# A change to a kernel

A Trainium2 kernel in Tile for eight cores. Each change is traced through the code before it is run; then its result is given, and at the end why.

## The inputs

From the reference program:

~~~python
kernel_name = 'mk_macaron_d1_jaxref_r8_1c05da'
_drawn_inputs = setup_float32
def setup_float32(seed: int=0):
    np.random.seed(seed)
    _w = jnp.asarray
    def _L0_attn_setup():
        import jax, jax.numpy as jnp
        import numpy as np
        LR = 0.001
        def _mlp(params, h):
            W1, b1, W2, b2 = params
            return jax.nn.silu(h @ W1 + b1) @ W2 + b2
        key = jax.random.key(0)
        ks = jax.random.split(key, 6)
        B, S, D = (8, 256, 128)
        sc = 1.0 / np.sqrt(D)
        x = jax.random.normal(ks[0], (B, S, D), dtype=jnp.float32)
        W_Q = jax.random.normal(ks[1], (D, D), dtype=jnp.float32) * sc
        W_KV = jax.random.normal(ks[2], (D, 2 * D), dtype=jnp.float32) * sc
        W1 = jax.random.normal(ks[3], (D, D), dtype=jnp.float32) * sc
        b1 = jnp.zeros((D,), dtype=jnp.float32)
        W2 = jax.random.normal(ks[4], (D, D), dtype=jnp.float32) * sc
        b2 = jnp.zeros((D,), dtype=jnp.float32)
        return {'x': x, 'W_Q': W_Q, 'W_KV': W_KV, 'W1': W1, 'b1': b1, 'W2': W2, 'b2': b2}
    _L0_attn_in = _L0_attn_setup()
    def _L0_ffn_setup():
        import jax, jax.numpy as jnp
        import numpy as np
        TOP_K = 2
        def _mlp(x, w_fc, w_proj):
            return jnp.square(jax.nn.relu(x @ w_fc.T)) @ w_proj.T
        key = jax.random.key(0)
        ks = jax.random.split(key, 6)
        B, S, D, E = (4, 256, 128, 8)
        d_ff = 4 * D
        x = jax.random.normal(ks[0], (B, S, D), dtype=jnp.float32)
        router_w = jax.random.normal(ks[1], (E, D), dtype=jnp.float32) * 0.02
        w_fc = jax.random.normal(ks[2], (E, d_ff, D), dtype=jnp.float32) * 0.02
        w_proj = jax.random.normal(ks[3], (E, D, d_ff), dtype=jnp.float32) * 0.02
        shared_fc = jax.random.normal(ks[4], (d_ff, D), dtype=jnp.float32) * 0.02
        shared_proj = jax.random.normal(ks[5], (D, d_ff), dtype=jnp.float32) * 0.02
        return {'x': x, 'router_w': router_w, 'w_fc': w_fc, 'w_proj': w_proj, 'shared_fc': shared_fc, 'shared_proj': shared_proj}
    _L0_ffn_in = _L0_ffn_setup()
    _d = {'L0_attn_x': _L0_attn_in['x'], 'L0_attn_W_Q': _L0_attn_in['W_Q'], 'L0_attn_W_KV': _L0_attn_in['W_KV'], 'L0_attn_W1': _L0_attn_in['W1'], 'L0_attn_b1': _L0_attn_in['b1'], 'L0_attn_W2': _L0_attn_in['W2'], 'L0_attn_b2': _L0_attn_in['b2'], 'L0_ffn_router_w': _L0_ffn_in['router_w'], 'L0_ffn_w_fc': _L0_ffn_in['w_fc'], 'L0_ffn_w_proj': _L0_ffn_in['w_proj'], 'L0_ffn_shared_fc': _L0_ffn_in['shared_fc'], 'L0_ffn_shared_proj': _L0_ffn_in['shared_proj']}
    _x0 = _d['L0_attn_x']
    _d['L0_attn_x'] = jax.random.normal(jax.random.fold_in(jax.random.key(0), 1), (2, 1024, 128), dtype=_x0.dtype)
    del _x0
    return _d
def setup_float32(seed=0):
    import zlib
    import numpy as np
    out = dict(_drawn_inputs(seed))
    spreads = {'L0_attn_b1': (0.0, 0.1), 'L0_attn_b2': (0.0, 0.1)}
    factors = {'L0_attn_W_KV': 4.576,
     'L0_ffn_router_w': 3.979,
     'L0_ffn_w_fc': 3.785,
     'L0_ffn_w_proj': 3.454}
    for name, (base, spread) in spreads.items():
        noise = np.random.default_rng([zlib.crc32(name.encode()), seed]).standard_normal(out[name].shape)
        drawn = base * np.exp(spread * noise) if base else spread * noise
        out[name] = jnp.asarray(drawn.astype(out[name].dtype))
    for name, factor in factors.items():
        out[name] = (out[name] * factor).astype(out[name].dtype)
    return out
def setup_inputs():
    return {k: jnp.asarray(v).astype(jnp.bfloat16) for k, v in setup_float32(0).items()}
~~~

## The kernel

This version passes the check below. Parts that the changes do not touch are left out, as marked.

~~~python
import concourse.bass as bass
import concourse.tile as tile
from concourse import mybir
F32 = mybir.dt.float32
BF = mybir.dt.bfloat16
H16 = mybir.dt.float16
ALU = mybir.AluOpType
ACT = mybir.ActivationFunctionType
AX = mybir.AxisListType
GROUP = [list(range(8))]
G = 0.001 * 2.0 / 256.0
NCH = 16
class Op:
    __slots__ = ("eng", "dur", "deps", "fn", "prio", "end", "succ", "nd", "seq", "kind", "rel")
class Sched:
    LAT = {"PE": 0.2, "ACT": 0.16, "DVE": 0.16, "POOL": 0.2}
    def __init__(self, rank):
        self.ops, self.last, self.rank = [], {}, rank
    def add(self, eng, dur, fn, reads=(), writes=(), allocs=(), tag="", rel=0.0):
        o = Op()
        o.eng, o.dur, o.fn, o.seq, o.rel = eng, dur, fn, len(self.ops), rel
        deps = set()
        for n in reads:
            deps.update(self.last[n][0])
        for n in allocs:
            w, r, _ = self.last.get(n, ([], [], None))
            deps.update(w)
            deps.update(r)
            self.last[n] = ([o], [], o)
        for n in writes:
            w, r, first = self.last.setdefault(n, ([], [], None))
            if first is not None:
                deps.add(first)
            deps.update(r)
            w.append(o)
        for n in reads:
            self.last[n][1].append(o)
        deps.discard(o)
        o.kind = " ".join([eng, *(n.split(".")[0] for n in (*allocs, *writes)), "<", *(n.split(".")[0] for n in reads), tag])
        o.deps = deps
        self.ops.append(o)
    def hop(self, a, b):
        return 0.0 if a.eng == b.eng == "PE" else self.LAT[a.eng]
    def plan(self):
        ops = self.ops
# ... lines 46 to 80 left out
    def emit(self, tc):
        with tc.manual_schedule(engines={mybir.EngineType.PE, mybir.EngineType.Activation,
                                         mybir.EngineType.DVE, mybir.EngineType.Pool}):
            for o in self.plan():
                o.fn()
RANK_SCAN = {
# ... lines 87 to 128 left out
RANK_A = {
# ... lines 130 to 161 left out
    "PE sm < n1 ": 4,
    "PE sm < xt rwt ": 1.6,
    "PE tp < ": 1.45,
    "PE y < h1 w1 ": 0.45,
    "POOL h1 < r ": 0.8,
    "POOL rs < rs ": 0.6,
}
RANK_B = {
    "ACT ex < ex ": 2.15,
    "ACT r < hp ": 1.2,
    "ACT xs < sm ": -1.3,
    "DVE acc0 < y cw acc0 ": 0.35,
    "DVE acc1 < y cw acc1 ": 0.65,
# ... lines 175 to 178 left out
    "DVE h1 < r ": -0.1,
    "DVE lm < sm ": -2.35,
    "DVE mk < ex mk ": -0.1,
    "DVE mk < lm mx0 mx1 ": 2.25,
    "DVE mv1 < st1 ": 0.15,
    "DVE mx0 < lm ": 1.45,
    "DVE mx1 < lm ": 2.7,
    "DVE n1 < x1 rs mv1 ": -0.2,
    "DVE rs < mv0 mv1 ": -0.6,
    "DVE st1 < x1 ": 0.75,
    "DVE x0 < ": 0.3,
    "DVE zz < ex ": 0.15,
    "PE sm < n0 ": 0.3,
    "PE sm < xt ": 0.75,
    "PE y < h1 ": 0.9,
    "POOL h1 < r ": -0.35,
    "POOL rs < rs ": -0.8,
}
WARM = {"a": 18, "z": 8, "g": 14, "b": 13}
def input_shard_spec():
    return {"L0_attn_x": (None, ("core_a", "core_b", "hbm"), None)}
def kernel(tc: tile.TileContext, ins: dict, outs: list) -> None:
    nc = tc.nc
    x = ins["L0_attn_x"]
    out = outs[0]
    V, S, P, T = nc.vector, nc.scalar, nc.gpsimd, nc.tensor
    with tc.sbuf_pool(name="const", bufs=1) as cp:
        x_in = cp.tile([128, 2, 128], BF, name="x_in")
        for b in range(2):
            (nc.sync if b == 0 else nc.scalar).dma_start(
                out=x_in[b * 64 : (b + 1) * 64, :, :],
                in_=x[b, :, :].rearrange("(p i) d -> p i d", i=2),
            )
        fcn = cp.tile([128, 9, 4, 128], BF, name="fcn")
        wpn = cp.tile([128, 9, 512], BF, name="wpn")
        nc.sync.dma_start(out=fcn[:, 8], in_=ins["L0_ffn_shared_fc"][:, :].rearrange("(p k) d -> p k d", k=4))
        nc.scalar.dma_start(out=wpn[:, 8], in_=ins["L0_ffn_shared_proj"][:, :])
        rw = cp.tile([8, 128], BF, name="rw")
        nc.scalar.dma_start(out=rw[:], in_=ins["L0_ffn_router_w"][:, :])
        for e in range(0, 8, 2):
            nc.sync.dma_start(
                out=fcn[:, e : e + 2],
                in_=ins["L0_ffn_w_fc"][e : e + 2, :, :].rearrange("e (p k) d -> p e k d", k=4),
            )
            nc.sync.dma_start(
                out=wpn[:, e : e + 2],
                in_=ins["L0_ffn_w_proj"][e : e + 2, :, :].rearrange("e d f -> d e f"),
            )
        wq = cp.tile([128, 128], BF, name="wq")
        wkv = cp.tile([128, 256], BF, name="wkv")
        w1n = cp.tile([128, 128], BF, name="w1n")
        w2n = cp.tile([128, 128], BF, name="w2n")
        brow = cp.tile([1, 2, 128], BF, name="brow")
        nc.sync.dma_start(out=wkv[:], in_=ins["L0_attn_W_KV"][:, :])
        nc.sync.dma_start(out=wq[:], in_=ins["L0_attn_W_Q"][:, :])
        nc.sync.dma_start(out=w1n[:], in_=ins["L0_attn_W1"][:, :])
        nc.sync.dma_start(out=w2n[:], in_=ins["L0_attn_W2"][:, :])
        nc.sync.dma_start(out=brow[:, 0, :], in_=ins["L0_attn_b1"][:].rearrange("(o d) -> o d", o=1))
        nc.sync.dma_start(out=brow[:, 1, :], in_=ins["L0_attn_b2"][:].rearrange("(o d) -> o d", o=1))
        maskgx = cp.tile([128, 256], F32, name="maskgx")
        maskg = cp.tile([128, 128], F32, name="maskg")
        idneg = cp.tile([128, 128], BF, name="idneg")
        onesneg = cp.tile([1, 128], BF, name="onesneg")
        ones16 = cp.tile([128, 128], H16, name="ones16")
        inv128 = cp.tile([128, 128], H16, name="inv128")
        id32 = cp.tile([128, 128], F32, name="id32")
        idb = cp.tile([128, 128], BF, name="idb")
        idh = cp.tile([128, 128], H16, name="idh")
        iw = [cp.tile([128, 512], H16, name=f"iw{i}") for i in range(2)]
        P.memset(id32[:], 1.0)
        P.affine_select(out=id32[:], in_=id32[:], compare_op=ALU.is_equal, fill=0.0, base=0,
                        pattern=[[1, 128]], channel_multiplier=-1)
        V.tensor_copy(idb[:], id32[:])
        V.tensor_copy(idh[:], id32[:])
        P.memset(maskgx[:], -0.5 * G)
        for g4 in range(4):
            P.affine_select(out=maskgx[g4 * 32 : (g4 + 1) * 32, 0:128], in_=maskgx[g4 * 32 : (g4 + 1) * 32, 0:128],
                            compare_op=ALU.is_gt, fill=0.0, base=-(g4 // 2),
                            pattern=[[1, 2], [0, 2], [2, 32]], channel_multiplier=-2)
        V.tensor_scalar(maskg[:], maskgx[:, 0:128], 2.0, None, op0=ALU.mult)
        V.tensor_scalar(idneg[:], id32[:], -1.0 / G, None, op0=ALU.mult)
        zero16 = cp.tile([128, 256], H16, name="zero16")
        junk = cp.tile([128, 1], F32, name="junk")
        jnk = cp.tile([128, 1], H16, name="jnk")
        V.memset(zero16[:], 0.0)
        V.memset(onesneg[:], -1.0 / G)
        V.memset(ones16[:], 1.0)
        V.memset(inv128[:], 1.0 / 128.0)
        mhalf = cp.tile([128, 2, 1], F32, name="mhalf")
        V.memset(mhalf[:], -0.5)
        for i in range(2):
            V.tensor_copy(iw[i][:, 0:128], idh[:])
        wt = cp.tile([128, 9, 8, 128], BF, name="wt")
        rwt = cp.tile([128, 8], F32, name="rwt")
        x1 = cp.tile([128, 2, 128], F32, name="x1")
        x2 = cp.tile([128, 2, 128], F32, name="x2")
        zt = cp.tile([128, 256], H16, name="zt")
        zq = cp.tile([128, 256], H16, name="zq")
        own = [cp.tile([128, 256], H16, name=f"own{i}") for i in range(4)]
        ktall, vall, kall, gall = (cp.tile([128, 16, 128], H16, name=f"all{i}") for i in range(4))
        qt = cp.tile([128, 256], H16, name="qt")
        ygat = cp.tile([128, 8, 256], BF, name="ygat")
        def warm(out, n):
            for _ in range(n):
                T.matmul(out, zero16[:, 0:128], zero16[:], start=True, stop=True, skip_group_check=True)
        def layernorm(s, sp, src, dst, tagp):
            st = sp.tile([128, 2, 6], F32, name=f"st{tagp}")
            mv = sp.tile([128, 2, 2], F32, name=f"mv{tagp}")
            rs = sp.tile([128, 2, 1], F32, name=f"rs{tagp}")
            for i in range(2):
                s.add("DVE", 0.2, lambda i=i: V.bn_stats(st[:, i, :], src[:, i, :]), reads=[f"x{i}"], allocs=[f"st{i}"])
            for i in range(2):
                s.add("DVE", 0.075, lambda i=i: V.bn_aggr(mv[:, i, :], st[:, i, :]), reads=[f"st{i}"], allocs=[f"mv{i}"])
            s.add("DVE", 0.07, lambda: V.tensor_scalar(rs[:], mv[:, :, 1:2], 1e-5, None, op0=ALU.add),
                  reads=["mv0", "mv1"], allocs=["rs"])
            s.add("POOL", 0.67, lambda: P.tensor_tensor(rs[:], rs[:], mhalf[:], op=ALU.pow), reads=["rs"], writes=["rs"])
            for i in range(2):
                s.add("DVE", 0.256, lambda i=i: V.tensor_scalar(dst[:, i, :], src[:, i, :], mv[:, i, 0:1], rs[:, i, :],
                                                                op0=ALU.subtract, op1=ALU.mult),
                      reads=[f"x{i}", "rs", f"mv{i}"], allocs=[f"n{i}"])
        def ffn(src, acc, dst, tagp, first):
            s = Sched(RANK_A if first else RANK_B)
            add = s.add
            MM = 0.066
            with tc.sbuf_pool(name=f"ffn{tagp}", bufs=1) as sp, tc.sbuf_pool(name=f"ffw{tagp}", bufs=4) as wp, \
                 tc.psum_pool(name=f"ffp{tagp}", bufs=1) as pp:
                t_ = {}
                add("ACT", 0.1, lambda: S.activation(junk[:], mhalf[:, 0, :], ACT.Exp))
                warm(pp.tile([128, 256], F32, tag="sm", bufs=1, name="warm")[:], WARM[tagp])
                NHP = 3 if first else 4
                ACT_W = (3, 7, 11, 15)
                POOL_SQ = (1, 3, 5, 7, 9, 11, 13, 15)
                NY = 2 if first else 3
                def sb(key, shape, dt, tag, bufs):
                    t_[key] = wp.tile(shape, dt, tag=tag, bufs=bufs, name=tag)
                    return t_[key]
                def ps(key, shape, dt, tag, bufs):
                    t_[key] = pp.tile(shape, dt, tag=tag, bufs=bufs, name=tag)
                    return t_[key]
                def mm(out, lhsT, rhs, start):
                    T.matmul(out, lhsT, rhs, start=start, stop=False, skip_group_check=True)
# ... lines 320 to 326 left out
                        def f(half=half):
                            tp = ps(("tp", n, half), [128, 4, 128], BF, "tp", 2)
                            for k in range(4):
                                w = wpn[:, e, k:512:4] if half else fcn[:, e, k, :]
                                T.transpose(tp[:, k, :], w, idb[:])
                        j = 2 * n + half
                        add("PE", 4 * MM, f, allocs=[f"tp.{j % 2}"], rel=rel)
                        def f(half=half):
                            V.tensor_copy(wt[:, e, 4 * half : 4 * half + 4], t_["tp", n, half][:])
                        def f2(half=half):
                            S.copy(wt[:, e, 4 * half : 4 * half + 4], t_["tp", n, half][:])
# ... lines 338 to 345 left out
                        def f(nb=nb, kk=kk):
                            hp = ps(("hp", nb), [128, 2, 256], F32, "hp", NHP)
                            for k in range(2):
                                mm(hp[:, k, :], wt[:, e, 2 * kk + k, :], xs16[:], k == 0)
                        add("PE", 4 * MM, f, reads=["xs", *([f"w0.{e}"] if first else [])], allocs=[f"hp.{nb % NHP}"])
                        def f(nb=nb, kk=kk):
                            r = sb(("r", nb), [128, 2, 256], H16, "r", 4)
                            S.activation(r[:], t_["hp", nb][:], ACT.Relu)
                        add("ACT", 0.478, f, reads=[f"hp.{nb % NHP}"], allocs=[f"r.{nb % 4}"])
                        pool = nb in POOL_SQ
                        def f(nb=nb, kk=kk, pool=pool):
                            if kk == 0:
                                sb(("h2", n), [128, 4, 256], H16, "h2", 4)
                            r = t_["r", nb]
                            (P if pool else V).tensor_tensor(t_["h2", n][:, 2 * kk : 2 * kk + 2, :], r[:], r[:], op=ALU.mult)
# ... lines 361 to 366 left out
                def proj(n):
                    e = order[n]
                    for kk in range(2):
                        def f(kk=kk):
                            if kk == 0:
                                ps(("y", n), [128, 2, 128], F32, "y", NY)
                            yp = t_["y", n]
                            for k in range(2 * kk, 2 * kk + 2):
                                for i in range(2):
                                    mm(yp[:, i, :], t_["h2", n][:, k, i * 128 : (i + 1) * 128], wt[:, e, 4 + k, :],
                                       k == 0 and i == 0)
                        rd = [f"h{kk}.{n % 4}", *([f"w1.{e}"] if first else [])]
                        if kk == 0:
                            add("PE", 4 * MM, f, reads=rd, allocs=[f"y.{n % NY}"])
                        else:
                            add("PE", 4 * MM, f, reads=rd, writes=[f"y.{n % NY}"])
                    if n == 0:
                        add("DVE", 0.335, lambda: V.scalar_tensor_tensor(acc[:], t_["y", 0][:], 32.0, src[:],
                                                                         op0=ALU.mult, op1=ALU.add),
                            reads=["y.0", "x0", "x1"], allocs=["acc0", "acc1"])
                        return
                    for i in range(2):
                        def f(i=i):
                            V.scalar_tensor_tensor((dst if n == 8 else acc)[:, i, :], t_["y", n][:, i, :],
                                                   cw[:, i, e : e + 1], acc[:, i, :], op0=ALU.mult, op1=ALU.add)
                        add("DVE", 0.26, f, reads=[f"y.{n % NY}", "cw", f"acc{i}"], writes=[f"acc{i}"])
                xn = sp.tile([128, 2, 128], F32, name=f"xn{tagp}")
                xt32 = sp.tile([128, 256], F32, name=f"xt32{tagp}")
                xs16 = sp.tile([128, 256], H16, name=f"xs16{tagp}")
                lm = sp.tile([128, 2, 16], F32, name=f"lm{tagp}")
                ex = sp.tile([128, 2, 16], F32, name=f"ex{tagp}")
                mk = sp.tile([128, 2, 8], F32, name=f"mk{tagp}")
                zz = sp.tile([128, 2, 1], F32, name=f"zz{tagp}")
                dn = sp.tile([128, 2, 1], F32, name=f"dn{tagp}")
                cw = sp.tile([128, 2, 8], F32, name=f"cw{tagp}")
                layernorm(s, sp, src, xn, tagp)
                def f():
                    xtp = ps("xtp", [128, 2, 128], F32, "sm", 1)
                    T.transpose(xtp[:, 0, :], xn[:, 0, :], id32[:])
# ... lines 406 to 411 left out
                if first:
                    prep_w(0)
                    def f():
                        rwp = ps("rwp", [128, 8], BF, "sm", 1)
                        T.transpose(rwp[:], rw[:], idb[:8, :8])
                    add("PE", 0.12, f, allocs=["sm"])
                    add("DVE", 0.075, lambda: V.tensor_copy(rwt[:], t_["rwp"][:]), reads=["sm"], allocs=["rwt"])
                def f():
                    lgp = ps("lgp", [128, 2, 8], F32, "sm", 1)
                    for i in range(2):
                        T.matmul(lgp[:, i, :], xt32[:, i * 128 : (i + 1) * 128], rwt[:], start=(i == 0), stop=True,
                                 skip_group_check=True)
                add("PE", 0.86, f, reads=["xt", *(["rwt"] if first else [])], allocs=["sm"])
                add("DVE", 0.08, lambda: V.tensor_copy(lm[:, :, 0:8], t_["lgp"][:]), reads=["sm"], allocs=["lm"])
                for i in range(2):
                    add("DVE", 0.077, lambda i=i: V.max(lm[:, i, 8:16], lm[:, i, 0:8]), reads=["lm"], allocs=[f"mx{i}"])
                add("DVE", 0.1, lambda: V.tensor_tensor(ex[:], lm[:], lm[:, :, 8:9].broadcast_to([128, 2, 16]), op=ALU.subtract),
                    reads=["lm", "mx0", "mx1"], allocs=["ex"])
                add("DVE", 0.085, lambda: V.tensor_tensor(mk[:], lm[:, :, 0:8], lm[:, :, 9:10].broadcast_to([128, 2, 8]), op=ALU.is_ge),
                    reads=["lm", "mx0", "mx1"], allocs=["mk"])
                add("ACT", 0.12, lambda: S.activation(ex[:], ex[:], ACT.Exp), reads=["ex"], writes=["ex"])
                add("DVE", 0.085, lambda: V.tensor_reduce(zz[:], ex[:, :, 0:8], axis=AX.X, op=ALU.add), reads=["ex"], allocs=["zz"])
                add("DVE", 0.07, lambda: V.tensor_tensor(dn[:], ex[:, :, 8:9], ex[:, :, 9:10], op=ALU.add), reads=["ex"], allocs=["dn"])
                add("DVE", 0.085, lambda: V.scalar_tensor_tensor(mk[:], ex[:, :, 0:8], 32.0, mk[:], op0=ALU.mult, op1=ALU.mult),
                    reads=["ex", "mk"], writes=["mk"])
                add("DVE", 0.07, lambda: V.scalar_tensor_tensor(dn[:], zz[:], 1e-9, dn[:], op0=ALU.mult, op1=ALU.max),
                    reads=["zz", "dn"], writes=["dn"])
                add("DVE", 0.07, lambda: V.reciprocal(dn[:], dn[:]), reads=["dn"], writes=["dn"], tag="r")
                add("DVE", 0.085, lambda: V.tensor_tensor(cw[:], mk[:], dn[:].broadcast_to([128, 2, 8]), op=ALU.mult),
                    reads=["mk", "dn"], allocs=["cw"])
                fc(0)
                for n in range(1, 9):
                    if first:
                        prep_w(n)
                    fc(n)
                    proj(n - 1)
                proj(8)
                s.emit(tc)
        ffn(x_in, x1, x1, "a", True)
        with tc.sbuf_pool(name="ss", bufs=2) as sp, tc.psum_pool(name="sps", bufs=1) as pp:
            aext = [cp.tile([128, 129], H16, name=f"aext{i}") for i in range(2)]
            for i in range(2):
                V.memset(aext[i][:, 128:129], 1.0)
            u = pp.tile([128, 512], F32, name="u")
            z16 = sp.tile([128, 2, 128], H16, name="z16")
            zs = Sched({})
            add = zs.add
            MM = 0.066
            t_ = {}
            def mm(out, lhsT, rhs, start=False):
                T.matmul(out, lhsT, rhs, start=start, stop=False, skip_group_check=True)
            def tl(key, shape, dt, tag, bufs=2):
                t_[key] = sp.tile(shape, dt, tag=tag, bufs=bufs, name=tag)
                return t_[key]
            def pt(key, shape, tag):
                t_[key] = pp.tile(shape, F32, tag=tag, bufs=1, name=tag)
                return t_[key]
            def w1_update(c):
                def f():
                    w = tl(("w1", c), [128, 256], H16, "w1")
                    S.activation(w[:], u[:, 0:256], ACT.Copy, scale=-0.5 * G)
                add("ACT", 0.264, f, reads=["u"], allocs=[f"w1.{c % 2}"])
            def b2_update(c, e1):
                if e1 is None:
                    def f():
                        q = pt(("bc", c), [128, 1], "sa")
                        mm(q[:], brow[:, 1, :], onesneg[:, 0:1], True)
                    add("PE", 0.03, f, allocs=["sa"])
                else:
                    def f():
                        q = pt(("bc", c), [128, 1], "sa")
                        mm(q[:], t_[e1][:], aext[1][:, 128:129], True)
                    add("PE", 0.03, f, reads=["e1"], allocs=["sa"], tag="b")
                def f():
                    b = tl(("b2", c), [128, 1], F32, "b2", 3)
                    if e1 is None:
                        V.tensor_scalar(b[:], t_["bc", c][:], -G, None, op0=ALU.mult)
                    else:
                        V.scalar_tensor_tensor(b[:], t_["bc", c][:], -G, t_["b2", c - 1][:], op0=ALU.mult, op1=ALU.add)
                add("DVE", 0.07, f, reads=["sa"], allocs=[f"b2.{c % 3}"])
            def w2_update(c):
                ix = iw[c % 2]
                add("DVE", 0.2, lambda: V.tensor_scalar(ix[:, 128:256], u[:, 256:384], -G, None, op0=ALU.mult),
                    reads=["u"], allocs=[f"iw.{c % 2}"])
                add("ACT", 0.158, lambda: S.activation(ix[:, 256:384], u[:, 384:512], ACT.Copy, scale=-G),
                    reads=["u"], allocs=[f"wy.{c % 2}"])
                def f():
                    w = pt(("wx", c), [128, 128], "sa")
                    mm(w[:], ix[:, 128:256], ix[:, 128:256], True)
                add("PE", MM, f, reads=[f"iw.{c % 2}"], allocs=["sa"])
                add("ACT", 0.158, lambda: S.copy(ix[:, 384:512], t_["wx", c][:]), reads=["sa"], allocs=[f"wz.{c % 2}"])
            def pre_g(c):
                def f():
                    gp = pt(("gp", c), [128, 128], "sa")
                    mm(gp[:], ktall[:, max(c - 1, 0), :], ktall[:, c, :], True)
                add("PE", MM, f, allocs=["sa"])
                def f():
                    g = tl(("gx", c), [128, 128], H16, "gg")
                    V.scalar_tensor_tensor(g[:], t_["gp", c][:], 1.0, maskgx[:, 128:256] if c else maskgx[:, 0:128],
                                           op0=ALU.add, op1=ALU.mult)
                add("DVE", 0.2, f, reads=["sa"], allocs=[f"gg.{c % 2}"])
            def b2_v(c):
                def f():
                    v = tl(("v", c), [128, 128], H16, "v")
                    V.tensor_scalar(v[:], vall[:, c, :], t_["b2", c][:], None, op0=ALU.add)
                add("DVE", 0.16, f, reads=[f"b2.{c % 3}"], allocs=[f"v.{c % 2}"])
            def h_base(c):
                def f():
                    ht = pt(("ht", c), [128, 128], "ht")
                    w1 = t_["w1", c]
                    mm(ht[:], w1[:, 0:128], ktall[:, c, :], True)
                    mm(ht[:], w1[:, 128:256], inv128[:])
                add("PE", 2 * MM, f, reads=[f"w1.{c % 2}"], allocs=["ht"])
                def f():
                    h = pt(("h", c), [128, 128], "h")
                    w1 = t_["w1", c]
                    mm(h[:], ktall[:, c, :], w1[:, 0:128], True)
                    mm(h[:], inv128[:], w1[:, 128:256])
                add("PE", 2 * MM, f, reads=[f"w1.{c % 2}"], allocs=["h"])
            def h_step(c, cross, dkey, dname):
                def f():
                    g = t_["gx", c][:] if cross or c == 0 else gall[:, c, :]
                    mm(t_["ht", c][:], t_[dkey][:], g)
                add("PE", MM, f, reads=[dname, *([f"gg.{c % 2}"] if cross or c == 0 else [])], writes=["ht"])
                def f():
                    g = t_["gx", c][:] if cross or c == 0 else gall[:, c, :]
                    mm(t_["h", c][:], g, t_[dkey][:])
                add("PE", MM, f, reads=[dname, *([f"gg.{c % 2}"] if cross or c == 0 else [])], writes=["h"])
            def acts(c, n):
                def f():
                    t = tl(("tt", c, n), [128, 128], F32, "tt")
                    S.activation(t[:], t_["ht", c][:], ACT.Tanh)
                add("ACT", 0.158, f, reads=["ht"], allocs=[f"tt{n}"])
                def f():
                    s = tl(("s", c, n), [128, 128], H16, "s")
                    S.activation(s[:], t_["h", c][:], ACT.Derivative_silu, scale=2.0)
                add("ACT", 0.158, f, reads=["h"], allocs=[f"s{n}"])
                def f():
                    a = tl(("at", c, n), [128, 128], H16, "at")
                    V.scalar_tensor_tensor(a[:], t_["tt", c, n][:], 1.0, t_["ht", c][:], op0=ALU.add, op1=ALU.mult)
                add("DVE", 0.2, f, reads=["ht", f"tt{n}"], allocs=[f"at{n}"])
            def a_token(c, n):
                def f():
                    a = pt(("ap", c, n), [128, 128], "sb")
                    mm(a[:], t_["at", c, n][:], idh[:], True)
                add("PE", MM, f, reads=[f"at{n}"], allocs=["sb"])
                def f():
                    (V.tensor_copy if n else S.copy)(aext[n][:, 0:128], t_["ap", c, n][:])
                add(*(("DVE", 0.2) if n else ("ACT", 0.158)), f, reads=["sb"], allocs=[f"a{n}"])
            def u1_add(c, dkey, dname):
                def f():
                    mm(u[:, 0:128], kall[:, c, :], t_[dkey][:])
                    mm(u[:, 128:256], ones16[:], t_[dkey][:])
                add("PE", 2 * MM, f, reads=[dname], writes=["u"])
            def f():
                mm(u[:, 0:128], idneg[:], w1n[:], True)
                mm(u[:, 128:256], onesneg[:], brow[:, 0, :])
                mm(u[:, 256:384], w2n[:], idneg[:])
                mm(u[:, 384:512], idneg[:], w2n[:])
            add("PE", 0.5, f, allocs=["u"])
            add("ACT", 1.4, lambda: S.activation(junk[:], mhalf[:, 0, :], ACT.Derivative_silu))
            for i in range(2):
                add("DVE", 0.0, lambda: None, allocs=[f"x{i}"])
            layernorm(zs, sp, x1, z16, "z")
            def f():
                warm(pt("warm", [128, 256], "ea")[:], WARM["z"])
            add("PE", 0.0, f, allocs=["ea"])
            def f():
                t_["ztp"] = pp.tile([128, 2, 128], H16, tag="pq", bufs=1, name="ztp")
                for i in range(2):
                    T.transpose(t_["ztp"][:, i, :], z16[:, i, :], idh[:])
# ... lines 583 to 586 left out
            def f():
                kp = pt("okt", [128, 256], "sa")
                mm(kp[:], wkv[:, 0:128], zt[:], True)
            add("PE", 2 * MM, f, reads=["zt"], allocs=["sa"])
            add("ACT", 0.264, lambda: S.copy(own[0][:], t_["okt"][:]), reads=["sa"], allocs=["own0"])
            def f():
                vp = pt("ovt", [128, 256], "sb")
                mm(vp[:], wkv[:, 128:256], zt[:], True)
            add("PE", 2 * MM, f, reads=["zt"], allocs=["sb"])
            add("DVE", 0.335, lambda: V.tensor_scalar(own[1][:], t_["ovt"][:], -1.0, None, op0=ALU.mult),
                reads=["sb"], allocs=["own1"])
            def f():
                kp = pt("ok", [128, 256], "ea")
                for i in range(2):
                    mm(kp[:, i * 128 : (i + 1) * 128], zt[:, i * 128 : (i + 1) * 128], wkv[:, 0:128], i == 0)
            add("PE", 2 * MM, f, reads=["zt"], allocs=["ea"])
            add("ACT", 0.264, lambda: S.copy(own[2][:], t_["ok"][:]), reads=["ea"], allocs=["own2"])
            def f():
                gp = pt("og", [128, 256], "fb")
                for i in range(2):
                    k = own[0][:, i * 128 : (i + 1) * 128]
                    mm(gp[:, i * 128 : (i + 1) * 128], k, k, i == 0)
# ... lines 609 to 621 left out
            with tc.collective(replica_groups=GROUP, shared_outs=[t[:] for t in alls], sems=4) as cc:
# ... lines 623 to 625 left out
                for t, sem in zip(alls, cc.sems):
                    cc.wait_inc(sem, 16, acquire=[t[:]])
            qp = pp.tile([128, 256], F32, tag="fb", bufs=1, name="qp")
            T.matmul(qp[:], wq[:], zq[:], start=True, stop=True)
            S.copy(qt[:], qp[:])
            warm(pp.tile([128, 256], F32, tag="ea", bufs=1, name="warm2")[:], WARM["g"])
            sc = Sched(RANK_SCAN)
            add = sc.add
            add("PE", 0.0, lambda: None, allocs=["u", "w1.0", "w1.1", "iw.0", "b2.0", "wz.0", "wy.0"])
            pre_g(0)
            b2_v(0)
            h_base(0)
            for c in range(NCH):
# ... lines 639 to 642 left out
                def f(c=c, ix=ix):
                    fb = pt(("fb", c, 0), [128, 128], "fb")
                    mm(fb[:], t_["v", c][:], ix[:, 128:256], True)
                add("PE", MM, f, reads=[vn, ixn], allocs=["fb"])
                def f(c=c):
                    mm(t_["fb", c, 0][:], t_["at", c, 0][:], iw[max(c - 1, 0) % 2][:, 384:512])
                add("PE", MM, f, reads=["at0", f"wz.{max(c - 1, 0) % 2}"], writes=["fb"])
                def f(c=c):
                    pq = pt(("pq", c), [128, 128], "pq")
                    mm(pq[:], t_["at", c, 0][:], t_["at", c, 0][:], True)
                add("PE", MM, f, reads=["at0"], allocs=["pq"])
                def f(c=c, ix=ix):
                    ea = pt(("ea", c, 0), [128, 256], "ea")
                    mm(ea[:], t_["v", c][:], ix[:, 0:256], True)
                add("PE", 2 * MM, f, reads=[vn, ixn], allocs=["ea"])
                def f(c=c, ix=ix):
                    mm(t_["ea", c, 0][:], t_["at", c, 0][:], ix[:, 256:512])
                add("PE", 2 * MM, f, reads=["at0", wyn, wzn], writes=["ea"])
                def f(c=c, ix=ix):
                    ep = pt(("ep", c), [128, 128], "sb")
                    mm(ep[:], ix[:, 0:128], t_["v", c][:], True)
                    mm(ep[:], ix[:, 256:384], t_["at", c, 0][:])
                add("PE", 2 * MM, f, reads=["at0", wyn, vn], allocs=["sb"])
                def f(c=c):
                    d = tl(("d", c, 0), [128, 128], H16, "d")
                    V.tensor_tensor(d[:], t_["fb", c, 0][:], t_["s", c, 0][:], op=ALU.mult)
                add("DVE", 0.06, lambda c=c: V.tensor_copy(jnk[:], t_["s", c, 0][:, 0:1]), reads=["s0"], allocs=["jk"])
                add("DVE", 0.2, f, reads=["fb", "s0", "jk"], allocs=["d0"])
                h_step(c, False, ("d", c, 0), "d0")
                def f(c=c):
                    l = tl(("l", c), [128, 128], H16, "l")
                    V.scalar_tensor_tensor(l[:], t_["pq", c][:], 1.0, maskg[:], op0=ALU.add, op1=ALU.mult)
                add("DVE", 0.2, f, reads=["pq"], allocs=["l"])
                def f(c=c):
                    e = tl(("et", c), [128, 128], H16, "et")
                    S.copy(e[:], t_["ep", c][:])
                add("ACT", 0.158, f, reads=["sb"], allocs=["et"])
                def f(c=c):
                    e = tl(("ef0", c), [128, 256], H16, "ef0")
                    S.copy(e[:], t_["ea", c, 0][:])
                add("ACT", 0.264, f, reads=["ea"], allocs=["ef0"])
                def f(c=c):
                    q = pt(("eq", c), [128, 128], "pq")
                    mm(q[:], t_["et", c][:], t_["et", c][:], True)
                add("PE", MM, f, reads=["et"], allocs=["pq"])
                def f(c=c):
                    m = tl(("m", c), [128, 128], H16, "m")
                    V.tensor_tensor(m[:], t_["eq", c][:], maskg[:], op=ALU.mult)
                add("DVE", 0.2, f, reads=["pq"], allocs=["m"])
                a_token(c, 0)
                if c and c < NCH - 1:
                    u1_add(c - 1, ("d", c - 1, 1), f"d1.{j}")
                    w1_update(c + 1)
                elif c:
                    u1_add(c - 1, ("d", c - 1, 1), f"d1.{j}")
                if c < NCH - 1:
                    pre_g(c + 1)
                acts(c, 1)
                def f(c=c, ix=ix):
                    fb = pt(("fb", c, 1), [128, 128], "fb")
                    mm(fb[:], t_["v", c][:], ix[:, 128:256], True)
                add("PE", MM, f, reads=[vn, ixn], allocs=["fb"])
                def f(c=c):
                    mm(t_["fb", c, 1][:], t_["m", c][:], aext[0][:, 0:128])
                add("PE", MM, f, reads=["m", "a0"], writes=["fb"])
                def f(c=c):
                    mm(t_["fb", c, 1][:], t_["l", c][:], t_["ef0", c][:, 128:256])
                add("PE", MM, f, reads=["l", "ef0"], writes=["fb"])
                def f(c=c, ix=ix):
                    mm(t_["fb", c, 1][:], t_["at", c, 1][:], ix[:, 384:512])
                add("PE", MM, f, reads=["at1", wzn], writes=["fb"])
                def f(c=c, ix=ix):
                    ea = pt(("ea", c, 1), [128, 128], "ea")
                    mm(ea[:], t_["v", c][:], ix[:, 0:128], True)
                add("PE", MM, f, reads=[vn], allocs=["ea"])
                def f(c=c):
                    mm(t_["ea", c, 1][:], t_["l", c][:], t_["ef0", c][:, 0:128])
                add("PE", MM, f, reads=["l", "ef0"], writes=["ea"])
                def f(c=c, ix=ix):
                    mm(t_["ea", c, 1][:], t_["at", c, 1][:], ix[:, 256:384])
                add("PE", MM, f, reads=["at1", wyn], writes=["ea"])
                def f(c=c):
                    d = tl(("d", c, 1), [128, 128], H16, "d1", 2)
                    V.tensor_tensor(d[:], t_["fb", c, 1][:], t_["s", c, 1][:], op=ALU.mult)
                add("DVE", 0.06, lambda c=c: V.tensor_copy(jnk[:], t_["s", c, 1][:, 0:1]), reads=["s1"], allocs=["jk"])
                add("DVE", 0.2, f, reads=["fb", "s1", "jk"], allocs=[f"d1.{i}"])
                def f(c=c):
                    e = tl(("e1", c), [128, 128], H16, "e1")
                    S.copy(e[:], t_["ea", c, 1][:])
                add("ACT", 0.158, f, reads=["ea"], allocs=["e1"])
                a_token(c, 1)
                if c < NCH - 1:
                    h_base(c + 1)
                    h_step(c + 1, True, ("d", c, 1), f"d1.{i}")
                def f(c=c):
                    mm(u[:, 256:384], t_["e1", c][:], aext[1][:, 0:128])
                    mm(u[:, 384:512], aext[1][:, 0:128], t_["e1", c][:])
                add("PE", 2 * MM, f, reads=["e1", "a1"], writes=["u"])
                b2_update(c + 1, ("e1", c))
                w2_update(c + 1)
                if c < NCH - 1:
                    b2_v(c + 1)
            u1_add(NCH - 1, ("d", NCH - 1, 1), f"d1.{(NCH - 1) % 2}")
            w1_update(NCH)
            sc.emit(tc)
            w1, w2, b2c = t_["w1", NCH], iw[NCH % 2], t_["b2", NCH]
            hq = pp.tile([128, 256], F32, tag="ea", bufs=1, name="hq")
            T.matmul(hq[:], w1[:, 0:128], qt[:], start=True, stop=True, skip_group_check=True)
            for i in range(2):
                T.matmul(hq[:, i * 128 : (i + 1) * 128], w1[:, 128:256], inv128[:], start=False, stop=True,
                         skip_group_check=True)
            tq = sp.tile([128, 256], F32, tag="tq", bufs=1, name="tq")
            aq = sp.tile([128, 256], H16, tag="aq", bufs=1, name="aq")
            S.activation(tq[:], hq[:], ACT.Tanh)
            V.scalar_tensor_tensor(aq[:], tq[:], 1.0, hq[:], op0=ALU.add, op1=ALU.mult)
            b2t = sp.tile([128, 128], H16, tag="b2t", bufs=1, name="b2t")
            V.tensor_scalar(b2t[:], ones16[:], b2c[:], None, op0=ALU.mult)
            xp = pp.tile([128, 2, 128], F32, tag="pq", bufs=1, name="xp")
            for i in range(2):
                T.matmul(xp[:, i, :], b2t[:], idh[:], start=(i == 0), stop=False, skip_group_check=True)
                T.matmul(xp[:, i, :], aq[:, i * 128 : (i + 1) * 128], w2[:, 256:384], start=False, stop=True,
                         skip_group_check=True)
            V.tensor_tensor(x2[:], xp[:], x1[:], op=ALU.add)
        y = cp.tile([128, 2, 128], BF, name="y")
        fl = cp.tile([1, 1], mybir.dt.int32, name="fl")
        V.tensor_copy(fl[:], zero16[0:1, 0:1])
        flag = nc.values_load(fl[:], min_val=0, max_val=1)
        ffn(x2, x2, y, "b", False)
        with tc.collective(replica_groups=GROUP, shared_outs=[ygat[:]], sems=1) as cc:
            cc.remote_dma_broadcast_einops(ygat[:], y[:].rearrange("p a b -> p (a b)"), remote_sem=cc.sems[0],
                                           repeat="R p f -> S p R f")
            cc.wait_inc(cc.sems[0], 16, acquire=[ygat[:]])
        for b in range(2):
            (nc.sync if b == 0 else nc.scalar).dma_start(
                out=out[b, :, :].rearrange("(r p i) d -> p r (i d)", i=2, p=64),
                in_=ygat[b * 64 : (b + 1) * 64, :, :],
            )
        with tc.If(flag > 0):
            for b in range(2):
                (nc.sync if b == 0 else nc.scalar).dma_start(
                    out=out[b, :, :].rearrange("(r p i) d -> p r (i d)", i=2, p=64),
                    in_=ygat[b * 64 : (b + 1) * 64, :, :],
                )
~~~

## The check

Each version is built for the chip and then run in the instruction-level simulator with its race detector on. The run must end, and the outputs must be finite and agree with the reference within bounds. A version can fail by a data race, a semaphore race, a deadlock, NaN or inf, wrong values, a read of memory that it has not written, or a refusal by the build. The simulator fills memory that was never written with NaN and refuses most reads of bytes that still belong to an earlier tile. Tile gives a tile its slot at its first write; tiles of one tag take their slots in the order in which the code first writes them, while other ready work may be reordered; a deadlock over slots is found when the kernel is built.

## Change 1, to the kernel above

~~~diff
--- before.py
+++ after.py
@@ -10,6 +10,7 @@
 GROUP = [list(range(8))]
 G = 0.001 * 2.0 / 256.0
 NCH = 16
+TAU = 0.2
 class Op:
     __slots__ = ("eng", "dur", "deps", "fn", "prio", "end", "succ", "nd", "seq", "kind", "rel")
 class Sched:
@@ -194,7 +195,7 @@
     "POOL h1 < r ": -0.35,
     "POOL rs < rs ": -0.8,
 }
-WARM = {"a": 18, "z": 8, "g": 14, "b": 13}
+WARM = {"a": 18, "z": 8, "g": 14, "b": 13, "c": 0}
 def input_shard_spec():
     return {"L0_attn_x": (None, ("core_a", "core_b", "hbm"), None)}
 def kernel(tc: tile.TileContext, ins: dict, outs: list) -> None:
@@ -264,6 +265,8 @@
         V.memset(onesneg[:], -1.0 / G)
         V.memset(ones16[:], 1.0)
         V.memset(inv128[:], 1.0 / 128.0)
+        ones32 = cp.tile([128, 1], F32, name="ones32")
+        V.memset(ones32[:], 1.0)
         mhalf = cp.tile([128, 2, 1], F32, name="mhalf")
         V.memset(mhalf[:], -0.5)
         for i in range(2):
@@ -278,6 +281,8 @@
         ktall, vall, kall, gall = (cp.tile([128, 16, 128], H16, name=f"all{i}") for i in range(4))
         qt = cp.tile([128, 256], H16, name="qt")
         ygat = cp.tile([128, 8, 256], BF, name="ygat")
+        gacc = cp.tile([128, 2, 2, 128], F32, name="gacc")
+        P.memset(gacc[:], 0.0)
         def warm(out, n):
             for _ in range(n):
                 T.matmul(out, zero16[:, 0:128], zero16[:], start=True, stop=True, skip_group_check=True)
@@ -447,6 +452,68 @@
                     proj(n - 1)
                 proj(8)
                 s.emit(tc)
+        def exact_scan():
+            with tc.sbuf_pool(name="xs", bufs=1) as sp, tc.psum_pool(name="xps", bufs=1) as pp:
+                wst = sp.tile([128, 3, 128], F32, name="wst")
+                bb = sp.tile([128, 2, 1], F32, name="bb")
+                ks, vs = (sp.tile([128, 16, 32, 2, 2], F32, name=n) for n in ("ks", "vs"))
+                for c in range(NCH):
+                    V.tensor_copy(ks[:, c], ktall[:, c, :].rearrange("d (i b p) -> d p i b", i=2, b=2))
+                    V.tensor_copy(vs[:, c], vall[:, c, :].rearrange("d (i b p) -> d p i b", i=2, b=2))
+                kf, vf = (t[:].rearrange("d c p i b -> d (c p i b)") for t in (ks, vs))
+                wtp = pp.tile([128, 128], BF, tag="w", name="wtp")
+                T.transpose(wtp[:], w2n[:], idb[:])
+                V.tensor_copy(wst[:, 2, :], wtp[:])
+                V.tensor_copy(wst[:, 0, :], w1n[:])
+                V.tensor_copy(wst[:, 1, :], w2n[:])
+                bp = pp.tile([128, 2], F32, tag="w", name="bp")
+                for i in range(2):
+                    T.matmul(bp[:, i : i + 1], brow[:, i, :], onesneg[:, 0:1], start=True, stop=True, skip_group_check=True)
+                V.tensor_scalar(bb[:, :, 0], bp[:], -G, None, op0=ALU.mult)
+                b1h = sp.tile([128, 1], F32, name="b1h")
+                pre, th, sl = (sp.tile([128, 2], F32, name=n) for n in ("pre", "th", "sl"))
+                ac = sp.tile([128, 4, 2], F32, name="ac")
+                rows = sp.tile([2, 4, 128], F32, name="rows")
+                sums = sp.tile([128, 2, 1], F32, name="sums")
+                hp, yp, dp = (pp.tile([128, 2], F32, name=n) for n in ("hp", "yp", "dp"))
+                rp = pp.tile([2, 4, 128], F32, name="rp")
+                gp = pp.tile([128, 3, 128], F32, name="gp")
+                with tc.For_i(0, 2048, 2) as t:
+                    V.tensor_copy(ac[:, 0, :], kf[:, bass.ds(t, 2)])
+                    V.tensor_scalar(b1h[:], bb[:, 0, :], 0.5, None, op0=ALU.mult)
+                    T.matmul(hp[:], wst[:, 0, :], ac[:, 0, :], start=True, stop=True)
+                    S.activation(th[:], hp[:], ACT.Tanh, bias=b1h[:], scale=0.5)
+                    S.activation(sl[:], hp[:], ACT.Derivative_silu, bias=bb[:, 0, :])
+                    V.tensor_scalar(pre[:], hp[:], 0.5, b1h[:], op0=ALU.mult, op1=ALU.add)
+                    V.scalar_tensor_tensor(ac[:, 1, :], th[:], 1.0, pre[:], op0=ALU.add, op1=ALU.mult)
+                    T.matmul(yp[:], wst[:, 1, :], ac[:, 1, :], start=True, stop=True)
+                    V.scalar_tensor_tensor(ac[:, 3, :], yp[:], bb[:, 1, :], vf[:, bass.ds(t, 2)], op0=ALU.add, op1=ALU.add)
+                    T.matmul(dp[:], wst[:, 2, :], ac[:, 3, :], start=True, stop=True)
+                    V.tensor_tensor(ac[:, 2, :], dp[:], sl[:], op=ALU.mult)
+                    for i in range(4):
+                        T.transpose(rp[:, i, :], ac[:, i, :], id32[:])
+                    V.tensor_copy(rows[:], rp[:])
+                    for i, (l, r) in enumerate(((0, 2), (1, 3), (3, 1))):
+                        T.matmul(gp[:, i, :], rows[:, l, :], rows[:, r, :], start=True, stop=True, skip_group_check=True)
+                    V.scalar_tensor_tensor(wst[:], gp[:], -G, wst[:], op0=ALU.mult, op1=ALU.add)
+                    V.tensor_reduce(sums[:], ac[:, 2:4, :], axis=AX.X, op=ALU.add)
+                    V.scalar_tensor_tensor(bb[:], sums[:], -G, bb[:], op0=ALU.mult, op1=ALU.add)
+                qf, tq, aq, hh = (sp.tile([128, 256], F32, name=n) for n in ("xqf", "xtq", "xaq", "xhh"))
+                b2t = sp.tile([128, 128], F32, name="xb2t")
+                hq = pp.tile([128, 256], F32, tag="w", name="xhq")
+                xp = pp.tile([128, 2, 128], F32, tag="w", name="xxp")
+                V.tensor_scalar(b1h[:], bb[:, 0, :], 0.5, None, op0=ALU.mult)
+                V.tensor_copy(qf[:], qt[:])
+                T.matmul(hq[:], wst[:, 0, :], qf[:], start=True, stop=True)
+                S.activation(tq[:], hq[:], ACT.Tanh, bias=b1h[:], scale=0.5)
+                V.tensor_scalar(hh[:], hq[:], 0.5, b1h[:], op0=ALU.mult, op1=ALU.add)
+                V.scalar_tensor_tensor(aq[:], tq[:], 1.0, hh[:], op0=ALU.add, op1=ALU.mult)
+                V.tensor_scalar(b2t[:], ones16[:], bb[:, 1, :], None, op0=ALU.mult)
+                for i in range(2):
+                    T.matmul(xp[:, i, :], b2t[:], id32[:], start=(i == 0), stop=False, skip_group_check=True)
+                    T.matmul(xp[:, i, :], aq[:, i * 128 : (i + 1) * 128], wst[:, 1, :], start=False, stop=True,
+                             skip_group_check=True)
+                V.tensor_tensor(x2[:], xp[:], x1[:], op=ALU.add)
         ffn(x_in, x1, x1, "a", True)
         with tc.sbuf_pool(name="ss", bufs=2) as sp, tc.psum_pool(name="sps", bufs=1) as pp:
             aext = [cp.tile([128, 129], H16, name=f"aext{i}") for i in range(2)]
@@ -563,6 +630,26 @@
                     mm(u[:, 0:128], kall[:, c, :], t_[dkey][:])
                     mm(u[:, 128:256], ones16[:], t_[dkey][:])
                 add("PE", 2 * MM, f, reads=[dname], writes=["u"])
+            def guard(c):
+                pairs = ((("d", c, 0), ("d", c, 1)), (("ef0", c), ("e1", c)))
+                reads = (("d0", f"d1.{c % 2}"), ("ef0", "e1"))
+                for g in range(2):
+                    for k in range(2):
+                        def f(g=g, k=k):
+                            if k == 0:
+                                tl(("gd", c, g), [128, 2, 128], F32, f"gd{g}")
+                            x1_ = t_[pairs[k][1]][:]
+                            P.tensor_tensor(t_["gd", c, g][:, k, :], x1_, x1_ if g else t_[pairs[k][0]][:, 0:128],
+                                            op=ALU.mult if g else ALU.subtract)
+                        add("POOL", 0.35, f, reads=reads[k][g:], **{"writes" if k else "allocs": [f"gd{g}"]})
+                    if g == 0:
+                        def f():
+                            p = t_["gd", c, 0]
+                            P.tensor_tensor(p[:], p[:], p[:], op=ALU.mult)
+                        add("POOL", 0.6, f, reads=["gd0"], writes=["gd0"])
+                    def f(g=g):
+                        P.tensor_tensor(gacc[:, g], gacc[:, g], t_["gd", c, g][:], op=ALU.add)
+                    add("POOL", 0.6, f, reads=[f"gd{g}"], writes=["gacc"])
             def f():
                 mm(u[:, 0:128], idneg[:], w1n[:], True)
                 mm(u[:, 128:256], onesneg[:], brow[:, 0, :])
@@ -664,7 +751,7 @@
                     mm(ep[:], ix[:, 256:384], t_["at", c, 0][:])
                 add("PE", 2 * MM, f, reads=["at0", wyn, vn], allocs=["sb"])
                 def f(c=c):
-                    d = tl(("d", c, 0), [128, 128], H16, "d")
+                    d = tl(("d", c, 0), [128, 128], H16, "d", 3)
                     V.tensor_tensor(d[:], t_["fb", c, 0][:], t_["s", c, 0][:], op=ALU.mult)
                 add("DVE", 0.06, lambda c=c: V.tensor_copy(jnk[:], t_["s", c, 0][:, 0:1]), reads=["s0"], allocs=["jk"])
                 add("DVE", 0.2, f, reads=["fb", "s0", "jk"], allocs=["d0"])
@@ -678,7 +765,7 @@
                     S.copy(e[:], t_["ep", c][:])
                 add("ACT", 0.158, f, reads=["sb"], allocs=["et"])
                 def f(c=c):
-                    e = tl(("ef0", c), [128, 256], H16, "ef0")
+                    e = tl(("ef0", c), [128, 256], H16, "ef0", 3)
                     S.copy(e[:], t_["ea", c, 0][:])
                 add("ACT", 0.264, f, reads=["ea"], allocs=["ef0"])
                 def f(c=c):
@@ -722,12 +809,12 @@
                     mm(t_["ea", c, 1][:], t_["at", c, 1][:], ix[:, 256:384])
                 add("PE", MM, f, reads=["at1", wyn], writes=["ea"])
                 def f(c=c):
-                    d = tl(("d", c, 1), [128, 128], H16, "d1", 2)
+                    d = tl(("d", c, 1), [128, 128], H16, "d1", 3)
                     V.tensor_tensor(d[:], t_["fb", c, 1][:], t_["s", c, 1][:], op=ALU.mult)
                 add("DVE", 0.06, lambda c=c: V.tensor_copy(jnk[:], t_["s", c, 1][:, 0:1]), reads=["s1"], allocs=["jk"])
                 add("DVE", 0.2, f, reads=["fb", "s1", "jk"], allocs=[f"d1.{i}"])
                 def f(c=c):
-                    e = tl(("e1", c), [128, 128], H16, "e1")
+                    e = tl(("e1", c), [128, 128], H16, "e1", 3)
                     S.copy(e[:], t_["ea", c, 1][:])
                 add("ACT", 0.158, f, reads=["ea"], allocs=["e1"])
                 a_token(c, 1)
@@ -738,6 +825,7 @@
                     mm(u[:, 256:384], t_["e1", c][:], aext[1][:, 0:128])
                     mm(u[:, 384:512], aext[1][:, 0:128], t_["e1", c][:])
                 add("PE", 2 * MM, f, reads=["e1", "a1"], writes=["u"])
+                guard(c)
                 b2_update(c + 1, ("e1", c))
                 w2_update(c + 1)
                 if c < NCH - 1:
@@ -764,22 +852,30 @@
                          skip_group_check=True)
             V.tensor_tensor(x2[:], xp[:], x1[:], op=ALU.add)
         y = cp.tile([128, 2, 128], BF, name="y")
-        fl = cp.tile([1, 1], mybir.dt.int32, name="fl")
-        V.tensor_copy(fl[:], zero16[0:1, 0:1])
-        flag = nc.values_load(fl[:], min_val=0, max_val=1)
         ffn(x2, x2, y, "b", False)
-        with tc.collective(replica_groups=GROUP, shared_outs=[ygat[:]], sems=1) as cc:
-            cc.remote_dma_broadcast_einops(ygat[:], y[:].rearrange("p a b -> p (a b)"), remote_sem=cc.sems[0],
-                                           repeat="R p f -> S p R f")
-            cc.wait_inc(cc.sems[0], 16, acquire=[ygat[:]])
-        for b in range(2):
-            (nc.sync if b == 0 else nc.scalar).dma_start(
-                out=out[b, :, :].rearrange("(r p i) d -> p r (i d)", i=2, p=64),
-                in_=ygat[b * 64 : (b + 1) * 64, :, :],
-            )
-        with tc.If(flag > 0):
+        def store():
+            with tc.collective(replica_groups=GROUP, shared_outs=[ygat[:]], sems=1) as cc:
+                cc.remote_dma_broadcast_einops(ygat[:], y[:].rearrange("p a b -> p (a b)"), remote_sem=cc.sems[0],
+                                               repeat="R p f -> S p R f")
+                cc.wait_inc(cc.sems[0], 16, acquire=[ygat[:]])
             for b in range(2):
                 (nc.sync if b == 0 else nc.scalar).dma_start(
                     out=out[b, :, :].rearrange("(r p i) d -> p r (i d)", i=2, p=64),
                     in_=ygat[b * 64 : (b + 1) * 64, :, :],
                 )
+        store()
+        sm, gd = (cp.tile([1, n, 1], F32, name=f"gsum{n}") for n in (4, 2))
+        ok = cp.tile([1, 1], mybir.dt.int32, name="ok")
+        with tc.psum_pool(name="gps", bufs=1) as pp:
+            gs = pp.tile([1, 4, 128], F32, name="gs")
+            T.matmul(gs[:].rearrange("o a b -> o (a b)"), ones32[:], gacc[:].rearrange("p a b c -> p (a b c)"),
+                     start=True, stop=True)
+            V.tensor_reduce(sm[:], gs[:], axis=AX.X, op=ALU.add)
+        V.scalar_tensor_tensor(gd[:], sm[:, 2:4, :], -TAU * TAU, sm[:, 0:2, :], op0=ALU.mult, op1=ALU.add)
+        V.tensor_scalar(gd[:], gd[:], 0.0, None, op0=ALU.is_le)
+        V.tensor_tensor(ok[:], gd[:, 0, :], gd[:, 1, :], op=ALU.mult)
+        good = nc.values_load(ok[:], min_val=0, max_val=1)
+        with tc.If(good < 1):
+            exact_scan()
+            ffn(x2, x2, y, "c", False)
+            store()
~~~

### Trace

1. Hunks in order.
 - `TAU = 0.2` is new, and `WARM` gains `"c": 0`.
 - `ones32` [128,1] F32 and `gacc` [128,2,2,128] F32 (2 KiB per partition) join the const pool; both are memset.
 - `exact_scan()` is new: SBUF pool `xs`, PSUM pool `xps`, a `tc.For_i(0, 2048, 2)`, and a write of `x2`.
 - `guard(c)` is new: Pool instructions, tags `gd0` and `gd1`, names `gd0`, `gd1`, `gacc`.
 - Tags `d`, `ef0`, `d1`, `e1` go to 3 slots; `guard(c)` is called once per chunk.
 - `fl` and `flag` go; `store()` wraps the final broadcast; `gs`, `sm`, `gd`, `ok` compute `good`; `tc.If(good < 1)` runs `exact_scan`, `ffn "c"` and a second `store`.

2. Guard operands. For `g=0` the code reads `reads[k][0:]`: k=0 gives `d0`, `d1.{c%2}`; k=1 gives `ef0`, `e1`. For `g=1`, `reads[k][1:]` gives `d1.x`, then `e1`, and the body reads only `x1_`. `t_["ef0", c][:, 0:128]` is half of a [128,256] tile, and `d` is [128,128], so both slices are [128,128] like `gd[:, k, :]`. All are SBUF, so the Pool engine's lack of a PSUM port is not touched. Keys `("d",c,0)`, `("d",c,1)`, `("ef0",c)`, `("e1",c)` are each created by the producer named in the reads. Operands agree with the declared names.

3. Does the planned order respect `gd0`? k=0 allocates; k=1 writes and `deps.add(first)` holds it behind k=0; the square reads `gd0`, so depends on `last["gd0"][0]`, both writers; then it appends itself to the writers, so the `gacc` add depends on it too. At c=1 the alloc depends on all writers and readers of c=0. For `gd1`, the add depends on both k writes. `writes=["gacc"]` creates no edge between adds, but order of additions is free, and they share one engine with Tile tracking the same bytes. No partial square can reach `gacc`.

4. Can the slots deadlock? Emission follows the dependency order.
 - c=0,1,2 take `d` slots 0,1,2; c=3 needs slot 0, that of c=0. `allocs=["d0"]` at c=1 already depended on every reader of c=0, guard included, so the reader was emitted earlier. c=15 takes slot 0 after c=12 on the same argument.
 - `ef0` and `e1` use one name each and behave the same.
 - `d1.{i}` alternates: d1 of c=3 reuses the slot of c=0, whose readers (guard, `h_step`, `u1_add`) are dependencies of the c=2 alloc of `d1.0`. Is c=2's d1 emitted before c=3's? c=3's d1 reads `fb`, whose `at0` comes from h of c=3, which `h_step(c+1, True, ...)` feeds with c=2's d1. Yes.
 - `gd0`, `gd1` have two slots each behind single names.
 The `plan` body is left out, so its tie-breaking is unseen. With dependencies honoured, no slot waits on a later instruction.

5. Does any guard read meet a recycled tile? Each read is traced to Tile through the tile object and its release depends on all accessors. The `ss` pool closes after the emit, while `gacc` lives in const. `gacc` is zeroed by `P.memset(gacc[:], 0.0)` before any add, so all 512 elements are defined.

6. Verdict arithmetic. `gs` is [1,4,128] F32 = 2048 bytes, exactly one bank; lhsT `ones32` [128,1], rhs [128,512], both F32; one matmul with `start=True`. `sm` indices 0,1 are the squared differences of d and e; 2,3 are the squares. `gd = sq * -0.04 + diff`, then `is_le 0` gives 1.0 or 0.0, and the product into int32 gives 1 or 0, inside `min_val=0, max_val=1`. Shapes [1,2,1] and [1,1] fit.

7. Would `good` be 1? W_KV times 4.576 makes k and v elements about 4.6. G is 7.8e-6. Cross terms k·k are about 240, d about 3; 128 masked terms shift the preactivation by roughly 0.05 to 0.2 against a spread near 4.6. For e, a·a is some 430, so the shift is of order 0.1 to 0.3 against about 6. The allowed ratio is 0.2 in rms over the whole scan. So `good` is 1 by a wide margin, as an estimate, and the branch is skipped. Every core gathers the same `ktall`, `vall`, `kall`, `gall`, so all cores agree.

8. The branch is still built, so its legality counts. PSUM in `xps`: tags `w`, `hp`, `yp`, `dp`, `rp` ([2,4,128] F32 = 2 KiB), `gp` (1.5 KiB): six of eight banks. `gps` has closed, and `ffn "c"` opens afterwards with `sm` 1, `hp` 4, `y` 3: eight. SBUF gains 16 KiB for `ks`, `vs` while `ffn` pools are closed; far from full.

9. Operands in `exact_scan`. Transposes: BF to BF for `wtp`, F32 to F32 for `rp[:, i, :]` ([128,2] to [2,128]). Outer products: K=2, [2,128] by [2,128], F32. Each `gp` slice starts its own group with nothing accumulating, so clearing bits does no harm. Vector instructions take at most one PSUM tensor: `yp` with `vf`, `dp` with `sl`, `gp` with `wst`. `bp` is -1/G·b, scaled by -G to b. `sums` accumulates in F32.

10. If taken, is the mathematics right? Chunk columns are (i b p) with time 2p+i, per the `maskgx` pattern; `ks` reorders to p, i, b, so two columns are one token of both batches. `vall` holds -v, so `yp + b2 + vf` is the error. `wst[:,2]` starts as W2 transposed and is updated by (3,1), matching. It computes the sequential recurrence.

11. Loop-carried tiles. `hp`, `ac`, `b1h` and others are created outside `For_i` but first written inside; `b1h` is written again after it. Each iteration writes `ac[:, 0..3]`, `rows`, `gp` fully before reading. `hq` is read by `tq` and `hh` before `xp` takes the `w` slot. How the builder places releases of a tile first written in a loop is not shown; the Trainium skill does not say.

12. Second `store()` in the branch: a collective, and a `manual_schedule` in `ffn "c"`, inside `tc.If`. The earlier `If` held only DMAs. Whether the builder accepts these is not shown. `WARM["c"]` of 0 leaves a `warm` tile unwritten; a tile takes its slot at its first write, so it holds no `sm` slot.

13. Removed waits. `flag`'s load went before `ffn "b"`; nothing depended on it. The new load reads `ok`, written just before. First `store()` keeps its `cc.wait_inc(cc.sems[0], 16, ...)` before the output DMAs, so the output values are those of the earlier path.

14. Weighing. No fault on the executed path. The riskiest executed access is the Pool read of `d0` and `ef0` late in a chunk, closed by the `reads` lists and the `allocs` dependencies of the next chunk. What remains is a build refusal over the loop, collective or manual schedule inside `If`, then a hang there; neither follows from a printed line. The forecast is a pass.

Verdict before the run: it passes the check (chance of passing: 74 in 100).

### Result

The version passed the check.

## Why change 1 passed

A near version read memory that it had not written, or went out of bounds:

~~~text
concourse.bass_interp.WorkerFailure: Worker process crashed during simulation: 1 (exit code 1), 2 (exit code 1), 3 (exit code 1), 4 (exit code 1), 5 (exit code 1), 6 (exit code 1), 7 (exit code 1), 8 (exit code 1)
Worker 1 raised RuntimeError: Attempt to read data for sbuf tensor gd0_2205 (id: 397) accessed memory that's potentially conflicting with
- gd0_2036 (line 531, id: 364)
(The other workers' errors are in this exception's `raised`, and on stderr.)
~~~

From that version to this one:

~~~diff
--- before.py
+++ after.py
@@ -647,5 +647,5 @@
                             p = t_["gd", c, 0]
                             P.tensor_tensor(p[:], p[:], p[:], op=ALU.mult)
-                        add("POOL", 0.6, f, writes=["gd0"])
+                        add("POOL", 0.6, f, reads=["gd0"], writes=["gd0"])
                     def f(g=g):
                         P.tensor_tensor(gacc[:, g], gacc[:, g], t_["gd", c, g][:], op=ALU.add)
~~~

It holds because `Sched.add` orders instructions only by the names they declare. The place most easily broken is the in-place square of `gd0`: `P.tensor_tensor(p[:], p[:], p[:], op=ALU.mult)` reads both halves, but two instructions fill them. k=0 needs `d0` and `d1`; k=1 needs `ef0` and `e1`, so it can become ready later.

With `reads=["gd0"]`, the line `deps.update(self.last[n][0])` puts the square behind both writers. With `writes=["gd0"]` alone, it gets `deps.add(first)`, which is the k=0 alloc, plus earlier readers; the k=1 writer is in neither list. `plan` may then emit the square before k=1, and Tile tracks the order in which instructions are emitted, so nothing repairs it.

The near version differs only in that argument. Its run stopped when a read of `gd0_2205` met bytes of `gd0_2036`. Tag `gd0` rotates two slots (`bufs=2` in `tl`), so the half that k=1 had not written still belonged to an earlier chunk's tile. The message names the two tiles but not the reading instruction. The only other reader of a `gd0` tile is the `gacc` add, whose `reads=[f"gd{g}"]` holds it behind every writer, so the reader is the square.

The deciding rule, that a write depends on the first writer and on readers but not on other writers, comes from the code.

On a chip. No chip run of this version is shown, and a pass in the simulator leaves that open.

The trace in hindsight. The forecast was right. Step 3 decided it: it took the square's declared read, listed both writers and kept them ahead.

Step 4 is false in one place: "`fb`, whose `at0` comes from h of c=3". `at0` is computed from `ht`, and the `fb` that the second d reads declares `at1`, `a0`, `m`, `l` and `ef0`, not `at0`; its ordering conclusion stands. Step 13's "nothing depended on it" is false too: the old `with tc.If(flag > 0):` read `flag`, and the change removes that block along with the load.

Step 7's margin and its claim that all cores gather the same arrays rest on an estimate and left-out lines; step 4 also leans on the left-out `plan`. The pass settles the doubt of steps 12 and 14 about the build: the builder accepts the loop, manual schedule and collective inside `tc.If`. Whether that branch executed is not shown.

To carry over. When an in-place instruction is added to a hand-written scheduler and must come after the scheduled instructions that fill its operand, check that it declares its operand as read as well as written, and that the read covers every instruction that filled a part of that tile.
